# A change to a kernel

A Trainium2 kernel in raw Bass. Each change is traced through the code before it is run; then its result is given, and at the end why.

## The inputs

The reference program's inputs, by name, type and shape:

~~~text
x: float32 [16, 64, 256]
ctx_2048: float32 [16, 64, 256]
mask_BxSxS2_ff0: float32 [16, 64, 64]
g_xattn: float32 [2]
g_ffn: float32 [2]
L0_xattn_Wq: float32 [256, 256]
L0_xattn_bq: float32 [256]
L0_xattn_Wk: float32 [256, 256]
L0_xattn_bk: float32 [256]
L0_xattn_Wv: float32 [256, 256]
L0_xattn_bv: float32 [256]
L0_ffn_w_gate: float32 [1024, 256]
L0_ffn_w_up: float32 [1024, 256]
L0_ffn_w_down: float32 [256, 1024]
L0_ffn_ln_weight: float32 [1024]
L1_xattn_ln_w: float32 [256]
L1_xattn_ln_b: float32 [256]
L1_xattn_wq: float32 [2048, 256]
L1_xattn_wq_scale: float32 []
L1_xattn_q_in_scale: float32 [256]
L1_xattn_wqx: float32 [2048, 256]
L1_xattn_wqx_scale: float32 []
L1_xattn_qx_in_scale: float32 [256]
L1_xattn_wk: float32 [1024, 256]
L1_xattn_wk_scale: float32 []
L1_xattn_k_in_scale: float32 [256]
L1_xattn_wv: float32 [1024, 256]
L1_xattn_wv_scale: float32 []
L1_xattn_v_in_scale: float32 [256]
L1_xattn_w_kv_x: float32 [2048, 256]
L1_xattn_qln_w: float32 [128]
L1_xattn_qln_b: float32 [128]
L1_xattn_kln_w: float32 [128]
L1_xattn_kln_b: float32 [128]
L1_xattn_qxln_w: float32 [128]
L1_xattn_qxln_b: float32 [128]
L1_xattn_kxln_w: float32 [128]
L1_xattn_kxln_b: float32 [128]
L1_xattn_wproj: float32 [256, 4096]
L1_xattn_proj_w_scale: float32 []
L1_xattn_proj_in_scale: float32 []
L1_xattn_proj_smooth: float32 [4096]
L1_ffn_W1: float32 [7, 256, 256]
L1_ffn_Wg: float32 [7, 256, 256]
L1_ffn_W2: float32 [7, 256, 256]
L1_ffn_Ws1: float32 [256, 256]
L1_ffn_Wsg: float32 [256, 256]
L1_ffn_Ws2: float32 [256, 256]
L1_ffn_gate_w: float32 [256, 7]
L1_ffn_gate_b: float32 [7]
L1_ffn_biases: float32 [7]
~~~

## The kernel

This version passes the check below. Parts that the changes do not touch are left out, as marked.

~~~python
from contextlib import ExitStack, contextmanager
from itertools import islice
import concourse.bass as bass
from concourse import mybir
F32 = mybir.dt.float32
F32R = mybir.dt.float32r
BF16 = mybir.dt.bfloat16
U16 = mybir.dt.uint16
ALU = mybir.AluOpType
ACT = mybir.ActivationFunctionType
AX = mybir.AxisListType
P = 128
# ... lines 13 to 23 left out
FP8_LEAST = 1.5 * 2.0 ** -6
FP8_SHIFT = 2.0 ** 20
# ... lines 26 to 39 left out
def flamingo_program(nc, t):
    ctx = ExitStack()
    with ctx:
# ... lines 43 to 53 left out
        with ExitStack() as right, ExitStack() as left:
# ... lines 55 to 62 left out
            with phase_semaphores(nc) as take:
                over_context.begin(left, take)
                gqa_pass(nc, t, k, over_tokens, following=over_context)
# ... lines 66 to 129 left out
class Ternary:
# ... lines 131 to 136 left out
    def begin(self, c, take):
# ... lines 138 to 143 left out
        self.inverse_done, self.scaled, self.clipped = take("tern_inverse_done"), take("tern_scaled"), take("tern_clipped")
# ... lines 145 to 148 left out
    def on_scalar(self, act, n):
        act.wait_ge(self.loaded[n], 16)
        self.nc.scalar.activation(self.values[n][:], self.raw[n][:], ACT.Abs, accum_out=self.colsum[:, n:n + 1]).then_inc(self.colsum_done, 1)
# ... lines 152 to 162 left out
    def clipping(self, dve, n):
        dve.wait_ge(self.scaled, n + 1)
        self.nc.vector.tensor_scalar(self.raw[n][:], self.raw[n][:], -1.0, MAGIC, ALU.max, ALU.add).then_inc(self.clipped, 1)
    def rounding(self, dve, n):
        dve.wait_ge(self.clipped, n + 1)
# ... lines 168 to 173 left out
class PassWeights:
    CH = 512
# ... lines 176 to 270 left out
    def scale(self, dve):
        V = self.nc.vector
# ... lines 273 to 280 left out
        V, s = self.nc.vector, self.sums[:, n % self.STAGES, :]
# ... lines 282 to 293 left out
    def on_vector(self):
        yield self.scale
# ... lines 296 to 300 left out
    def high(self, act, n):
        kind, at = self.kinds[n][0], self.slot(n)
        if kind in "qk":
            act.wait_ge(self.centred, self.centred_count(n))
        self.arrived(act, n)
        if kind == "p":
            last = self.nc.scalar.activation(self.p_hi[:, 4 * at:4 * at + 4, :].rearrange("p h f -> p (h f)"), self.stage[n % self.STAGES][:], ACT.Copy)
        else:
            for c_ in range(KT):
                last = self.nc.scalar.activation(self.w_hi[at][:, c_, :], self.stage[n % self.STAGES][:, c_ * self.CH:(c_ + 1) * self.CH],
                                                 ACT.Copy, scale=self.sc[:, "qkv".index(kind), c_:c_ + 1])
        last.then_inc(self.hi_done, 1)
    def on_scalar(self):
        yield lambda act: act.wait_ge(self.scales, 4 if self.cross else 6)
        for n in range(len(self.kinds)):
            if self.split[n]:
                yield lambda act, n=n: self.high(act, n)
# ... lines 318 to 535 left out
def bitnet(nc, t, k, tern, weights):
    with phase_semaphores(nc) as take, ExitStack() as c:
# ... lines 538 to 652 left out
        def _(act):
            steps = weights.on_scalar()
            for s in range(GROUPS):
# ... lines 656 to 664 left out
                for n in range(2 * ST):
# ... lines 666 to 669 left out
                    nc.scalar.activation(silu[:, n % 2, :], gp[n % 2][:], ACT.Silu, scale=dg[:, j:j + 1]).then_inc(q["silu_done"], 1)
# ... lines 671 to 720 left out
def quantize_tokens(nc, t, k):
    with phase_semaphores(nc) as take, ExitStack() as c:
# ... lines 723 to 726 left out
        N = ST * P
# ... lines 728 to 731 left out
        yb, kb, big = sb("yb", [P, 4, N], BF16), sb("kb", [P, 4, N], BF16), sb("big", [P, 4, N])
        ln1, ln2 = LayerNorm(nc, c, take, "n_ln1", k), LayerNorm(nc, c, take, "n_ln2", k)
        tp = [c.enter_context(nc.psum_tensor(f"n_tp{i}", [P, N], F32)) for i in range(GROUPS * KT)]
        q = {n: sem(n) for n in ("loaded", "inv_done", "normed", "normed2", "turned", "lnT_done", "y_done", "clipped", "abs_done",
                                 "k_done", "big_done", "xq_done")}
# ... lines 737 to 744 left out
        def _(pool):
            def subtract(u):
                s, w = u // W, u % W
                pool.wait_ge(q["big_done"], u + 1)
                nc.gpsimd.tensor_tensor(k["xq"][:, w // KT, w % KT, s * N:(s + 1) * N], big[:, u % 4, :], kb[:, u % 4, :],
# ... lines 750 to 759 left out
        def _(dve):
# ... lines 761 to 766 left out
            def round_two(u0):
                two = (u0, u0 + 1)
                for u in two:
                    dve.wait_ge(q["y_done"], u + 1)
                    V.tensor_scalar(yb[:, u % 4, :], yb[:, u % 4, :], FP8_MAX, -FP8_MAX, ALU.min, ALU.max).then_inc(q["clipped"], 1)
                for u in two:
                    if u >= 4:
                        dve.wait_ge(q["xq_done"], u - 3)
                    dve.wait_ge(q["clipped"], u + 1)
                    V.tensor_scalar(kb[:, u % 4, :].bitcast(U16), yb[:, u % 4, :].bitcast(U16), 0x7FFF, None,
                                    ALU.bitwise_and).then_inc(q["abs_done"], 1)
                for u in two:
                    dve.wait_ge(q["abs_done"], u + 1)
                    V.tensor_scalar(kb[:, u % 4, :], kb[:, u % 4, :], FP8_LEAST, FP8_SHIFT, ALU.max, ALU.mult).then_inc(q["k_done"], 1)
                for u in two:
                    dve.wait_ge(q["k_done"], u + 1)
                    V.tensor_tensor(big[:, u % 4, :], yb[:, u % 4, :], kb[:, u % 4, :], ALU.add).then_inc(q["big_done"], 1)
# ... lines 784 to 793 left out
        def _(act):
            def turned(s):
                act.wait_ge(q["turned"], s + 1)
                for c_ in range(KT):
                    nc.scalar.activation(lnT[:, s, c_, :], tp[s * KT + c_][:], ACT.Identity, bias=lb[:, c_:c_ + 1],
                                         scale=lw[:, c_:c_ + 1]).then_inc(q["lnT_done"], 1)
            def over_scale(u):
# ... lines 801 to 804 left out
                nc.scalar.activation(yb[:, u % 4, :], lnT[:, s, w % KT, :], ACT.Copy, scale=inv[:, w:w + 1]).then_inc(q["y_done"], 1)
# ... lines 806 to 821 left out
def gqa_pass(nc, t, k, weights, following=None):
    cross = weights.cross
    L = "x2" if cross else "c2"
    with phase_semaphores(nc) as take, ExitStack() as c:
# ... lines 826 to 831 left out
        CH = 512
# ... lines 833 to 850 left out
        yb, kb, big = sb("yb", [P, 2, 2 * CH], BF16), sb("kb", [P, 2, 2 * CH], BF16), sb("big", [P, 2, 2 * CH])
# ... lines 852 to 860 left out
        names = ("ctx_loaded", "xqc_done", "ctxc_done", "qkv_done", "turned", "sc_done", "pt_done", "pv_done", "y_done", "sq_done", "tev_done",
                 "vev_done", "exp_done", "ptev_done", "ss_done", "qn_done", "max_done", "sub_done", "sum_done", "rec_done",
                 "pn_done", "q1_done", "clipped", "abs_done", "k_done", "big_done", "cat_done", "x_done", "ve_done", "rs_done")
# ... lines 864 to 874 left out
        with nc.Block() as block:
            @block.sync
            def _(sp):
# ... lines 878 to 884 left out
                if following:
                    following.load_small(sp, t)
                    sp.wait_ge(q["qkv_done"], TILES * NC)
                    following.load(sp, t, range(NN))
                    following.load_rest(sp, t)
            @block.gpsimd
            def _(pool):
# ... lines 892 to 910 left out
                def fp8(n, h):
# ... lines 912 to 914 left out
                    G.tensor_tensor(cat[:, h].rearrange("p h (b s) -> p b h s", b=2), big[:, h, :].rearrange("p (b h s) -> p b h s", b=2, s=SEQ),
                                    kb[:, h, :].rearrange("p (b h s) -> p b h s", b=2, s=SEQ), ALU.subtract).then_inc(q["cat_done"], 1)
# ... lines 917 to 921 left out
                    copy_context(0, 0)
                    copy_context(1, 1)
                    for i in range(NN):
                        rstd(n, i, first)
                    if cross:
                        pool.wait_ge(q["ctx_loaded"], 32)
                def both(n, par, first):
                    prepare = cross and first
                    rstd(n + 1, 0, False)
                    rstd(n + 1, 1, False)
                    if not (isinstance(n, int) and n == TILES - 2):
                        copy_tile(n + 2, par, True)
                        copy_context(n + 2, par)
                    normalise(n, 0)
                    if prepare:
                        weights.low_output(pool, NN)
                    rstd(n + 1, 2, False)
                    rstd(n + 1, 3, False)
                    normalise(n, 1)
                    if prepare:
                        weights.low_output(pool, NN + 1)
                    rstd(n + 1, 4, False)
                    rstd(n + 1, 5, False)
                    fp8(n, 0)
                    if prepare:
                        weights.low_output(pool, NN + 2)
                    fp8(n, 1)
                    if prepare:
                        weights.low_output(pool, NN + 3)
                def alone(n, par):
                    def centre(*chunks):
                        for m in chunks if following else ():
                            following.centre(pool, m)
                    normalise(n, 0)
                    centre(0)
                    normalise(n, 1)
                    centre(1, 2)
                    fp8(n, 0)
                    centre(3, 4)
                    fp8(n, 1)
                    centre(5)
                run(pool, ahead, both, alone, lambda n: None)
            @block.vector
            def _(dve):
                V = nc.vector
                def sums(n, i):
                    dve.wait_ge(q["sq_done"], n * NN + i + 1)
                    V.tensor_reduce(ss[:, i % 2, :], sq[:, i % 2, :].rearrange("p (h d) -> p h d", d=D), AX.X, ALU.add).then_inc(q["ss_done"], 1)
                    dve.wait_ge(q["ss_done"], n * NN + i + 1)
                    V.tensor_scalar(ve[:, i % 2, :], ss[:, i % 2, :], 1.0 / D, LN_EPS, ALU.mult, ALU.add).then_inc(q["ve_done"], 1)
                def scale(n, i, first):
                    dve.wait_ge(q["rs_done"], n * NN + i + 1)
                    if not (first and i < 2):
                        dve.wait_ge(q["turned"], n * NN + i - 1)
                    V.tensor_tensor(qn[:, i % 2, :].rearrange("p (h d) -> p h d", d=D), proj[PROJ_BANK[i]][:].rearrange("p (h d) -> p h d", d=D),
                                    bcast(rs[:, i % 2, :], 2, D), ALU.mult).then_inc(q["qn_done"], 1)
                def less_max(n, h, first):
                    dve.wait_ge(q["sc_done"], n * 2 + h + 1)
                    s3 = sp_[:].rearrange("p (g s) -> p g s", s=SEQ)
                    V.tensor_reduce(mx[:, h, :], s3, AX.X, ALU.max).then_inc(q["max_done"], 1)
                    dve.wait_ge(q["max_done"], n * 2 + h + 1)
                    if not first:
                        dve.wait_ge(q["pt_done"], n * 2 + h - 1)
                    V.tensor_tensor(ex[:, h, :].rearrange("p (g s) -> p g s", s=SEQ), s3, bcast(mx[:, h, :], 2, SEQ),
                                    ALU.subtract).then_inc(q["sub_done"], 1)
                def total(n, h, first):
                    e3 = ex[:, h, :].rearrange("p (g s) -> p g s", s=SEQ)
                    dve.wait_ge(q["exp_done"], n * 2 + h + 1)
                    V.tensor_reduce(sm[:, h, :], e3, AX.X, ALU.add).then_inc(q["sum_done"], 1)
                    dve.wait_ge(q["sum_done"], n * 2 + h + 1)
                    if not first:
                        dve.wait_ge(q["pn_done"], n * 2 + h - 1)
                    V.reciprocal(rc[:, h, :], sm[:, h, :]).then_inc(q["rec_done"], 1)
                def unload(n, h, first):
                    dve.wait_ge(q["pv_done"], n * 2 + h + 1)
                    if not first:
                        dve.wait_ge(q["big_done"], n * 2 + h - 1)
                    V.tensor_tensor(yb[:, h, :].rearrange("p (b h s) -> p b h s", b=2, s=SEQ),
                                    op[:].rearrange("p b (h s) -> p b h s", s=SEQ),
                                    bcast(bcast(ismooth[:, 2 * GH * h:2 * GH * (h + 1)], 1, 2), 3, SEQ), ALU.mult).then_inc(q["q1_done"], 1)
# ... lines 1002 to 1013 stand in the diff
                    tile = k["x"][:].rearrange("p n e -> p (n e)")[:, bass.ds(n * E, E)]
                    dve.wait_ge(q["y_done"], n + 1)
                    V.scalar_tensor_tensor(tile, proj[OUT_BANK][:, 0:E], coef[:, 1:2], tile, ALU.mult, ALU.add).then_inc(q["x_done"], 1)
                def ahead(n, par, first):
                    for i in range(0, NN, 2):
                        sums(n, i)
                        sums(n, i + 1)
                        scale(n, i, first)
                        scale(n, i + 1, first)
                def both(n, par, first):
                    m = n + 1
                    less_max(n, 0, first)
                    sums(m, 0)
                    sums(m, 1)
                    less_max(n, 1, first)
                    scale(m, 0, False)
                    total(n, 0, first)
                    scale(m, 1, False)
                    total(n, 1, first)
                    if not first:
                        add_x(n - 1)
                    sums(m, 2)
                    sums(m, 3)
                    scale(m, 2, False)
                    sums(m, 4)
                    scale(m, 3, False)
                    unload(n, 0, first)
                    sums(m, 5)
                    scale(m, 4, False)
                    rounding(n, 0, first)
# ... lines 1044 to 1049 stand in the diff
                            {"scale": following.scale, "mean": following.mean, "low": following.low}[step](dve, *m)
                    less_max(n, 0, False)
                    prepare(("scale",))
                    total(n, 0, False)
                    less_max(n, 1, False)
                    prepare(("mean", 0))
                    total(n, 1, False)
                    add_x(n - 1)
# ... lines 1058 to 1066 stand in the diff
            def _(act):
                A = nc.scalar
                def square(n, i, first):
                    act.wait_ge(q["qkv_done"], n * NC + i + 1)
                    if not (first and i < 2):
                        act.wait_ge(q["ss_done"], n * NN + i - 1)
                    A.activation(sq[:, i % 2, :], proj[PROJ_BANK[i]][:], ACT.Square).then_inc(q["sq_done"], 1)
                def keep_qk(n, i, par):
                    act.wait_ge(q["turned"], n * NN + i + 1)
                    kind, at = CHUNKS[i]
                    w, at = (0, 4 * at) if kind == "q" else (2, HEADS + 4 * at)
                    A.activation(qkT[:, par, at:at + 4, :], turns[TURN_BANK[i]][:].rearrange("p (h m) -> p h m", h=4), ACT.Identity,
                                 bias=lnp[:, w + 1:w + 2], scale=lnp[:, w:w + 1]).then_inc(q["tev_done"], 1)
                def keep_v(n, i, par):
                    act.wait_ge(q["qkv_done"], n * NC + NN + i + 1)
                    A.activation(v[:, par, i * CH:(i + 1) * CH], proj[PROJ_BANK[NN + i]][:], ACT.Copy).then_inc(q["vev_done"], 1)
                def exponent(n, h):
                    act.wait_ge(q["sub_done"], n * 2 + h + 1)
                    A.activation(ex[:, h, :], ex[:, h, :], ACT.Exp, scale=D ** -0.5).then_inc(q["exp_done"], 1)
# ... lines 1086 to 1091 stand in the diff
                    for i in range(2, NN):
                        keep_qk(n, i - 2, par)
                        square(n, i, first)
                    keep_v(n, 0, par)
                    keep_qk(n, NN - 2, par)
                    keep_v(n, 1, par)
                    keep_qk(n, NN - 1, par)
                def both(n, par, first):
                    m, mp = n + 1, 1 - par
                    prepare = cross and first
                    square(m, 0, False)
                    exponent(n, 0)
                    square(m, 1, False)
                    exponent(n, 1)
                    if prepare:
                        weights.high(act, NN)
                    square(m, 2, False)
                    keep_qk(m, 0, mp)
                    if prepare:
                        weights.high(act, NN + 1)
                    square(m, 3, False)
                    keep_pT(n, 0)
                    if prepare:
                        weights.high(act, NN + 2)
                    square(m, 4, False)
                    keep_qk(m, 1, mp)
                    square(m, 5, False)
                    keep_pT(n, 1)
                    keep_v(m, 0, mp)
                    keep_qk(m, 2, mp)
                    keep_qk(m, 3, mp)
                    if prepare:
# ... lines 1124 to 1140 stand in the diff
            def _(pe):
                T = nc.tensor
                def project(n, i, par, first):
                    if i == 0:
                        pe.wait_ge(q["xqc_done"], n + 1)
                        if cross:
                            pe.wait_ge(q["ctxc_done"], n + 1)
                    if cross and first and i == NN:
                        pe.wait_ge(weights.rest_loaded, 16 * NK)
                    if i == 0 and not first:
                        pe.wait_ge(q["qn_done"], n * NN)
                    if i == 1 and not first:
                        pe.wait_ge(q["vev_done"], n * NK - 1)
                    if i in (2, 3):
                        pe.wait_ge(q["qn_done"], n * NN + i - 1)
                    if i == 4 and not first and not (isinstance(n, int) and n == 1):
                        pe.wait_ge(q["x_done"], n - 1)
                    if i > 4:
                        pe.wait_ge(q["qn_done"], n * NN + i - 2)
                    bank = proj[PROJ_BANK[i]][:]
                    kind, at = CHUNKS[i]
                    if kind == "q" or not cross:
                        v_, at = {"q": (0, at), "k": (1, NQ + at), "v": (2, NN + at)}[kind]
                        for c_ in range(KT):
                            for part in range(2):
                                last = T.matmul(bank, xqc[:, par, v_ * KT + c_, :], (w_hi, w_lo)[part][at][:, c_, :],
                                                start=c_ == 0 and part == 0, stop=c_ == KT - 1 and part == 1)
                    else:
                        at += 0 if kind == "k" else NK
                        for c_ in range(KT):
                            last = T.matmul(bank, ctxc[:, par, c_, :], w_ctx[:, at, c_, :], start=c_ == 0, stop=c_ == KT - 1)
                    last.then_inc(q["qkv_done"], 1)
                def turn(n, i, first):
                    pe.wait_ge(q["qn_done"], n * NN + i + 1)
                    if i == 0 and not first:
                        pe.wait_ge(q["tev_done"], n * NN - 1)
                    if i in (1, 3):
                        pe.wait_ge(q["tev_done"], n * NN + i)
                    if i == 2 and not first:
                        pe.wait_ge(q["ptev_done"], n * 2 - 1)
                    if i == 4:
                        pe.wait_ge(q["tev_done"], n * NN + 2)
                        if not first:
                            pe.wait_ge(q["ptev_done"], n * 2)
                    if i == 5:
                        pe.wait_ge(q["tev_done"], n * NN + 4)
                    bank = turns[TURN_BANK[i]]
                    for h in range(4):
                        out = bank[:, h * P:(h + 1) * P]
                        if CHUNKS[i][0] == "q":
                            out = bank[:].rearrange("p (g b h s) -> p g h b s", g=2, b=2, h=2)[:, h // 2, h % 2]
                        last = T.transpose(out, qn[:, i % 2, h * D:(h + 1) * D], k["ident"][:])
                    last.then_inc(q["turned"], 1)
                def scores(n, h, par, first):
                    pe.wait_ge(q["tev_done"], n * NN + (h + 1) * NN // 2)
                    if not (first and h == 0):
                        pe.wait_ge(q["sub_done"], n * 2 + h)
                    for g in range(GH):
                        kv = h * GH + g
                        for b in range(2):
                            rows = slice(b * SEQ, (b + 1) * SEQ)
                            last = T.matmul(sp_[:, (g * 2 + b) * SEQ:(g * 2 + b + 1) * SEQ], qkT[:, par, 2 * kv + b, :],
                                            qkT[:, par, HEADS + kv, rows], start=True, stop=True)
                    last.then_inc(q["sc_done"], 1)
                def turn_p(n, h, alone):
                    pe.wait_ge(q["pn_done"], n * 2 + h + 1)
                    if h == 0 or alone:
                        pe.wait_ge(q["tev_done"], n * NN + NN)
                    else:
                        pe.wait_ge(q["tev_done"], n * NN + NN + 2)
                    for g in range(GH):
                        last = T.transpose(turns[PROBS_BANK[h]][:, g * P:(g + 1) * P], ex[:, h, g * P:(g + 1) * P], k["ident"][:])
                    last.then_inc(q["pt_done"], 1)
                def attend(n, h, par, first):
                    pe.wait_ge(q["ptev_done"], n * 2 + h + 1)
                    pe.wait_ge(q["vev_done"], n * NK + NK)
                    if not (first and h == 0):
                        pe.wait_ge(q["q1_done"], n * 2 + h)
                    for g in range(GH):
                        kv = h * GH + g
# ... lines 1221 to 1225 left out
                def output(n):
                    if cross and isinstance(n, int) and n == 0:
                        weights.ready(pe, NN + 3)
                    pe.wait_ge(q["cat_done"], n * 2 + 2)
# ... lines 1230 to 1274 left out
def moe(nc, t, k):
    with phase_semaphores(nc) as take, ExitStack() as c:
# ... lines 1277 to 1282 left out
        N, NE, X = ST * P, EXPERTS + 1, EXPERTS
# ... lines 1284 to 1570 left out
~~~

## The check

Each version is built for the chip and then run in the instruction-level simulator with its race detector on. The run must end, and the outputs must be finite and agree with the reference within bounds. A version can fail by a data race, a semaphore race, a deadlock, NaN or inf, wrong values, a read of memory that it has not written, or a refusal by the build. The simulator fills memory that was never written with NaN and refuses most reads of bytes that still belong to an earlier tile.

## Change 1, to the kernel above

~~~diff
--- before.py
+++ after.py
@@ -1002,12 +1002,9 @@
                 def rounding(n, h, first):
                     dve.wait_ge(q["q1_done"], n * 2 + h + 1)
                     V.tensor_scalar(yb[:, h, :], yb[:, h, :], FP8_MAX, -FP8_MAX, ALU.min, ALU.max).then_inc(q["clipped"], 1)
-                    if not first:
-                        dve.wait_ge(q["cat_done"], n * 2 + h - 1)
-                    dve.wait_ge(q["clipped"], n * 2 + h + 1)
-                    V.tensor_scalar(kb[:, h, :].bitcast(U16), yb[:, h, :].bitcast(U16), 0x7FFF, None, ALU.bitwise_and).then_inc(q["abs_done"], 1)
+                def lift(n, h):
                     dve.wait_ge(q["abs_done"], n * 2 + h + 1)
-                    V.tensor_scalar(kb[:, h, :], kb[:, h, :], FP8_LEAST, FP8_SHIFT, ALU.max, ALU.mult).then_inc(q["k_done"], 1)
+                    V.tensor_scalar(kb[:, h, :], kb[:, h, :], FP8_LEAST * FP8_SHIFT, None, ALU.max).then_inc(q["k_done"], 1)
                     dve.wait_ge(q["k_done"], n * 2 + h + 1)
                     V.tensor_tensor(big[:, h, :], yb[:, h, :], kb[:, h, :], ALU.add).then_inc(q["big_done"], 1)
                 def add_x(n):
@@ -1044,6 +1041,8 @@
                     scale(m, 5, False)
                     unload(n, 1, first)
                     rounding(n, 1, first)
+                    lift(n, 0)
+                    lift(n, 1)
                 def alone(n, par):
                     def prepare(*steps):
                         for step, *m in steps if following else ():
@@ -1058,9 +1057,11 @@
                     prepare(("mean", 1), ("mean", 2))
                     unload(n, 0, False)
                     rounding(n, 0, False)
+                    lift(n, 0)
                     prepare(("low", 1), ("mean", 3), ("low", 2), ("mean", 4))
                     unload(n, 1, False)
                     rounding(n, 1, False)
+                    lift(n, 1)
                     prepare(("mean", 5), ("low", 4), ("low", 5))
                 run(dve, ahead, both, alone, add_x)
             @block.scalar
@@ -1086,6 +1087,11 @@
                 def keep_pT(n, h):
                     act.wait_ge(q["pt_done"], n * 2 + h + 1)
                     A.activation(pT[:, h], turns[PROBS_BANK[h]][:].rearrange("p (g m) -> p g m", g=GH), ACT.Copy).then_inc(q["ptev_done"], 1)
+                def magnitude(n, h, first):
+                    act.wait_ge(q["clipped"], n * 2 + h + 1)
+                    if not first:
+                        act.wait_ge(q["cat_done"], n * 2 + h - 1)
+                    A.activation(kb[:, h, :], yb[:, h, :], ACT.Abs, scale=FP8_SHIFT).then_inc(q["abs_done"], 1)
                 def ahead(n, par, first):
                     square(n, 0, first)
                     square(n, 1, first)
@@ -1124,17 +1130,23 @@
                         weights.high(act, NN + 3)
                     keep_v(m, 1, mp)
                     keep_qk(m, 4, mp)
+                    magnitude(n, 0, first)
                     keep_qk(m, 5, mp)
+                    magnitude(n, 1, first)
                 def alone(n, par):
                     exponent(n, 0)
                     exponent(n, 1)
                     keep_pT(n, 0)
+                    magnitude(n, 0, False)
                     if following:
                         act.wait_ge(following.scales, 4)
                         following.high(act, 1)
                     keep_pT(n, 1)
                     if following:
-                        for m in (2, 4, 5):
+                        following.high(act, 2)
+                    magnitude(n, 1, False)
+                    if following:
+                        for m in (4, 5):
                             following.high(act, m)
                 run(act, ahead, both, alone, lambda n: None)
             @block.tensor
~~~

### Trace

1. Hunks in order.
   - DVE `rounding`: keeps only the clip of `yb`. It loses the `cat_done` and `clipped` waits and the `bitwise_and` that wrote `kb`.
   - New `lift(n, h)`: waits `abs_done`, takes the max on `kb`, then writes `big`.
   - DVE `both`: both lifts follow `rounding(n, 1)`.
   - DVE `alone`: one lift follows each rounding.
   - ACT `magnitude`: waits `clipped` and `cat_done`, writes `kb` from `yb`, increments `abs_done`.
   - ACT `both`: `magnitude(n, 0)` before `keep_qk(m, 5)`, `magnitude(n, 1)` after it.
   - ACT `alone`: `magnitude(n, 0)` after `keep_pT(n, 0)`, `magnitude(n, 1)` between `high(2)` and `high(4)`.

2. Is the arithmetic the same? The old form was max(|y|, 1.5·2^-6)·2^20. The new form is max(|y·2^20|, 1.5·2^14). Scaling by a power of two is exact in bf16, and 1.5·2^14 = 24576 is exact too. The Trainium skill's ScalarE page has the affine applied before the function, so `Abs` with `scale=FP8_SHIFT` gives |2^20·y|, and it gives abs a budget of 1 ULP. A 1-ULP fp32 error would matter only at a bf16 rounding tie; the exact product already lies on a bf16 value and rounds back to it. Values match.

3. Legality. `ACT.Abs` already appears in `Ternary.on_scalar`, and a float `scale` in `exponent`. `kb` and `yb` are SBUF bf16 of width 2·CH = 1024, the same shape on both sides. `tensor_scalar(..., value, None, ALU.max)` has the form of the removed `bitwise_and` call. No buffer or semaphore name is new; "clipped" and "abs_done" are in `names`.

4. Removed waits: `cat_done >= 2n+h-1` and `clipped >= 2n+h+1`, both now in `magnitude`.
   - Count: `fp8(n-1, h)` makes `cat_done` 2(n-1)+h+1 = 2n+h-1. For n=1, h=0 it is 1; for h=1 it is 2. This matches.
   - WAR on `kb`: ACT waits for that fp8, which itself consumed the previous `kb` and `big`.
   - WAR on `big`: `lift` has no `cat_done` wait. It waits `abs_done >= 2n+h+1`; ACT is the sole producer and increments on completion of `magnitude(n,h)`, which starts only after `cat_done`. The order is transitive and complete.
   - RAW on the clipped `yb` in `lift`: clip, `clipped`, magnitude, `abs_done`, lift. Closed the same way.

5. Can `unload` overwrite `yb` while ACT reads it? `unload(n,h)` waits `big_done >= 2n+h-1`, which is `lift(n-1,h)` done. For n=1, h=0 that is 1; for h=1 it is 2. Lift follows `abs_done`, hence the ACT read ended. First trip: nothing earlier exists, and `first` skips `cat_done` on ACT and `big_done` on DVE.

6. Does `lift(n, 0)` held behind `unload(n, 1)` make a cycle in `both`? `unload(n,1)` waits `pv_done` 2n+2 and `big_done` 2n. The latter is `lift(n-1,1)`, finished earlier in DVE order. `attend(n,1)` waits `ptev_done` 2n+2, `vev_done` and `q1_done` 2n+1. None needs `big_done` or `cat_done` of tile n. Pool's `rstd(n+1, 4)` and `rstd(n+1, 5)` come before `fp8(n, 0)`, so `scale(m, 4)` and `scale(m, 5)` do not wait on the delayed fp8.

7. Does ACT block itself? Before `magnitude(n,0)` stand `keep_v(m,1)` and `keep_qk(m,4)`. The latter needs `turned` 6m+5, hence `qn_done` 6m+5 from `scale(m,4)`, which DVE runs before `rounding(n,0)`. `magnitude(n,0)` then needs the first clip; it follows `unload(n,0)`, fed by `keep_pT(n,0)` earlier on ACT. Is anything on that path waiting for `keep_qk(m,5)`, now behind it? `scale(m,5)` needs `turned` 6m+4; `turn(m,3)` needs `tev_done` 6m+3, given by `keep_qk(m,2)`. `turn(m,5)` needs `tev_done` 6m+4, from `keep_qk(m,3)`. Both precede the magnitude. `magnitude(n,1)` stands after `keep_qk(m,5)`, so PE may turn chunk 5 before or after `attend(n,1)`. The PE program's order of calls is left out; no printed wait before `attend(n,1)` refers to later ACT work.

8. First trip with `prepare`: `low_output(NN+2)` and `(NN+3)` on Pool now sit behind a later `fp8(0,0)`. ACT's `high(NN..NN+3)` all precede `magnitude(0,0)`. Could `high(NN+3)` need a stage freed by `low_output(NN+2)`? Only with a single stage, while `n % self.STAGES` is used as a ring; its size and `arrived` are left out. `weights.ready(pe, NN+3)` is needed by `output(0)` alone, which also waits `cat_done` 2.

9. Next trip: `output(n)` waits `cat_done` 2n+2, fed by both lifts at the end of DVE's `both(n)`. `add_x(n)` is in the following trip, so DVE never waits for its own later lift. `square(m+1,0)` on ACT is now behind `magnitude(n,1)`, but DVE first asks for it in the following trip's `sums`, after both lifts.

10. `alone`, n = TILES-1. DVE: `unload(n,0)`, clip, `lift(n,0)`, low 1, mean 3, low 2, mean 4, `unload(n,1)`, clip, `lift(n,1)`. ACT: `keep_pT(n,0)`, `magnitude(n,0)`, high 1, `keep_pT(n,1)`, high 2, `magnitude(n,1)`, high 4, high 5. Low 2 needs at most high 2, which comes before `magnitude(n,1)`; had high 2 stayed after it, DVE and ACT would have waited on each other. High 2 needs the centring of chunk 2; Pool does `centre(1, 2)` before `fp8(n,0)`, from means 1 and 2 that DVE issued before `unload(n,0)`. Low 4 and low 5 follow `lift(n,1)`, so high 4 and 5 are reachable. Pool's `centre(3, 4)` needs `fp8(n,0)` and means 3 and 4, all before `unload(n,1)`. The order of `hi_done` increments, 1, 2, 4, 5, is unchanged. The bodies of `mean` and `low` are left out.

11. Semaphore sources: `abs_done` only from ACT, `clipped` only from DVE. Each increment is by 1 in queue order, with no shared producer.

12. Weighing: no fault was found. The riskiest accesses are DVE's write of `big` without its own `cat_done` wait, closed by `act.wait_ge(q["cat_done"], n * 2 + h - 1)` ahead of `abs_done`, and the ACT order in `alone`, closed by `following.high(act, 2)` before `magnitude(n, 1, False)`. The forecast is a pass; the remaining doubt lies in the unprinted PE order and weight helpers.

Verdict before the run: it passes the check (chance of passing: 89 in 100).

### Result

The version passed the check. It also gave the right result on a Trainium2 chip.

## Why change 1 passed

A near version deadlocked:

~~~text
DeadlockException: Deadlock detected!
simulate(): machine quiescent with 10 timeline(s) still parked — deadlock:
  Core 0: DVE waits for ACT, ACT waits for DVE.
  The program has branches, so an instruction said to be still to come may never run.
  Core 0: DVE is stuck at I-2389 (TensorScalarPtr, kernel.py:290): x_hi_done (Sem109) is 1 and must be >= 2. ACT I-2807 (Activation, kernel.py:310) would add 1, but comes 4 instructions after I-2802, where ACT is stuck; 6 more instructions would add to it.
[cut]
~~~

From that version to this one:

~~~diff
--- before.py
+++ after.py
@@ -1143,7 +1143,9 @@
                         following.high(act, 1)
                     keep_pT(n, 1)
+                    if following:
+                        following.high(act, 2)
                     magnitude(n, 1, False)
                     if following:
-                        for m in (2, 4, 5):
+                        for m in (4, 5):
                             following.high(act, m)
                 run(act, ahead, both, alone, lambda n: None)
~~~

In `alone`, DVE and ACT feed each other both ways. DVE runs `("low", 2)` before `unload(n, 1, False)` and `rounding(n, 1, False)`. ACT's new `magnitude(n, 1, False)` waits for `clipped` at 2n+2, which only that second `rounding` gives. So whatever `("low", 2)` needs from ACT must stand ahead of `magnitude(n, 1, False)`. The line that does this is `following.high(act, 2)`, printed after `keep_pT(n, 1)`.

The near version had chunk 2 in the loop `for m in (2, 4, 5)` after the magnitude. Its message says `x_hi_done` is 1 and must be >= 2: `high(act, 1)` had added its one, and DVE wanted the second. ACT I-2807 would add it but stands after I-2802, where ACT is stuck; I-2802 is likely the `magnitude` wait for a clip that DVE had not reached. DVE's stuck instruction is likely in `low`, whose body is left out. The rule comes from the code: each queue runs in its program order, so two such waits close a cycle.

The buffers are also ordered. `lift` writes `big` without a `cat_done` wait of its own, but its `abs_done` wait is met only by `magnitude`, which, after the first trip, waited for `cat_done` at 2n+h-1 first. `unload` waits for `big_done`, so it cannot overwrite `yb` during the ACT read.

The trace in hindsight. The forecast was right. Step 10 decided it: it says that, had high 2 stayed after `magnitude(n,1)`, "DVE and ACT would have waited on each other", which the near version's message shows. Step 4 closed the `kb` and `big` ordering and step 5 the reuse of `yb`. The pass settles the doubts of steps 7, 8 and 10 for the simulated run: the PE call order, the stage ring with `arrived`, and the bodies of `mean` and `low` are left out, and those steps rested on them in part. The right result on the chip is a separate run.

To carry over. When a step moves from one engine's queue to another's and waits for a late result of the first engine, list what the first engine still needs from the second before it gives that result, and check that all of it is issued ahead of the new wait.
